# A change to a kernel

A Trainium2 kernel in Tile. Each change is traced through the code before it is run; then its result is given, and at the end why.

## The inputs

From the reference program:

~~~python
kernel_name = 'mk_flamingo_gated_d4_seqx_r8_5b54b5'
~~~

The reference program's inputs, by name, type and shape:

~~~text
x: float32 [32, 128, 128]
ctx_2048: float32 [32, 128, 256]
itok_Bx1_68_817: int32 [32, 1]
mask_BxS2_ik0: int32 [32, 128]
mask_BxS2_if0: int32 [32, 128]
g_xattn: float32 [4]
g_ffn: float32 [4]
L0_xattn_b: float32 [128]
L0_ffn_w1_w: float32 [512, 128]
L0_ffn_w1_s: float32 [512]
L0_ffn_w2_w: float32 [512, 128]
L0_ffn_w2_s: float32 [512]
L0_ffn_h1_w: float32 [512, 512]
L0_ffn_h1_s: float32 [512]
L0_ffn_h2_w: float32 [512, 512]
L0_ffn_h2_s: float32 [512]
L0_ffn_w3_w: float32 [128, 512]
L0_ffn_w3_s: float32 [128]
L1_xattn_w_qkv: float32 [384, 128]
L1_xattn_w_proj: float32 [128, 128]
L1_xattn_b_proj: float32 [128]
L1_ffn_g1: float32 [128]
L1_ffn_g2: float32 [128]
L1_ffn_w_down: float32 [128, 64]
L1_ffn_wq: float32 [64, 64]
L1_ffn_wk: float32 [64, 64]
L1_ffn_wv: float32 [64, 64]
L1_ffn_w_up: float32 [64, 128]
L1_ffn_router_w: float32 [128, 8]
L1_ffn_w1: float32 [8, 128, 256]
L1_ffn_w2: float32 [8, 256, 128]
L1_ffn_w3: float32 [8, 128, 256]
L2_xattn_b: float32 [1]
L2_ffn_gamma: float32 [128]
L2_ffn_beta: float32 [128]
L2_ffn_Wg: float32 [8, 128]
L2_ffn_bg: float32 [8]
L2_ffn_W1: float32 [8, 512, 128]
L2_ffn_b1: float32 [8, 512]
L2_ffn_W2: float32 [8, 128, 512]
L2_ffn_b2: float32 [8, 128]
L3_xattn_W_in: float32 [128, 128]
L3_xattn_b_in: float32 [128]
L3_xattn_g_res: float32 [128]
L3_xattn_g_init: float32 [256]
L3_ffn_w_gate: float32 [512, 128]
L3_ffn_w_up: float32 [512, 128]
L3_ffn_w_down: float32 [128, 512]
~~~

## The kernel

This version passes the check below. Parts that the changes do not touch are left out, as marked.

~~~python
import math
from contextlib import ExitStack
from itertools import chain
import ml_dtypes
import numpy as np
import concourse.bass as bass
import concourse.tile as tile
from concourse import mybir
from concourse._compat import with_exitstack
F32 = mybir.dt.float32
F32R = mybir.dt.float32r
BF = mybir.dt.bfloat16
# ... lines 13 to 18 left out
P = 128
NB = 4
E = 8
SLOTS = 512
CAP = 4096
D = 128
EPS = 1e-5
MORE = (2 * CAP - E) // SLOTS
BLOCKS = E * CAP // SLOTS + MORE + 1
MAGIC = 12582912.0
class _Cols:
    def __init__(self, **widths):
        self.at, self.n = {}, 0
        for name, w in widths.items():
            self.at[name] = (self.n, w)
            self.n += w
    def __call__(self, t, name, parts=slice(None)):
        a, w = self.at[name]
        return t[parts, a : a + w]
CST = _Cols(
# ... lines 39 to 42 left out
COL = _Cols(
    s1=4, s2=4, h1s=4, h2s=4, w3s=1, g1=1, g2=1, gamma=1, beta=1, g_res=1, b=1,
)
ROW = _Cols(g_init=128, b_proj=128, b_in=128, bg=8, gates=8, b=1)
W0 = _Cols(w1=512, w2=512, h1=2048, h2=2048, w3=512)
WA = _Cols(qkv=384, proj=128, down=64, q=64, qs=64, k=64, ks=64, v=64, up=128, router=8)
# ... lines 49 to 72 left out
):
    nc = tc.nc
    B = x.shape[0]
    NG = B // NB
    cp = ctx.enter_context(tc.tile_pool(name="const", bufs=1))
    row = cp.tile([P, ROW.n], F32, name="row")
# ... lines 79 to 83 left out
    col = cp.tile([P, COL.n], F32, name="col")
# ... lines 85 to 87 left out
    dram = ctx.enter_context(tc.tile_pool(name="stacks", bufs=1, space=DRAM))
    xs = []
# ... lines 90 to 100 left out
    wa = cp.tile([P, WA.n], F32, name="wa")
# ... lines 102 to 109 left out
    ones = CST(cst, "ones")
# ... lines 111 to 113 left out
    ones_row = ones[0:1, :]
# ... lines 115 to 119 left out
    n_units_seen, n_avs = [0], [0]
    bias0 = cp.tile([P, B], F32, name="bias0")
# ... lines 122 to 124 left out
    bias2 = cp.tile([P, B], F32, name="bias2")
# ... lines 126 to 134 left out
    with tc.tile_pool(name="prep", bufs=1) as pp, tc.tile_pool(name="prep_ps", bufs=2, space=PSUM) as ppp:
        for name, bias in (("bias0", bias0), ("bias2", bias2)):
# ... lines 137 to 139 left out
            tp = ppp.tile([3 * B, P], BF, tag="tp", name=f"tp_{name}")
# ... lines 141 to 154 left out
        sq = pool.tile([P, NB, D], F32, tag="scr", name="sq")
# ... lines 156 to 159 left out
    def layernorm(pool, a, tag="y", bufs=None, halves=False):
        s = pool.tile([P, NB], F32, tag="st", name="s")
        nc.vector.tensor_reduce(s, a, AX.X, ALU.add)
        nc.vector.tensor_scalar(s, s, -1.0 / D, None, ALU.mult)
        xc = pool.tile([P, NB, D], F32, tag="scr", name="xc")
        nc.vector.tensor_tensor(xc, a, bc(s), ALU.add)
        r = rms_scale(pool, xc)
        y = pool.tile([P, NB, D], F32, tag=tag, name="y", bufs=bufs)
        if halves:
            for e in range(2):
                nc.vector.tensor_tensor(
                    y[:, :, 64 * e : 64 * (e + 1)].rearrange("p b (h d) -> p b h d", d=8),
                    xc.rearrange("p b (h e d) -> p e b h d", e=2, d=8)[:, e],
                    r[:, :, None, None].to_broadcast([P, NB, 8, 8]), ALU.mult,
                )
        else:
            nc.vector.tensor_tensor(y, xc, bc(r), ALU.mult)
        return y
    def transposed(psum, a, n=D, bufs=None):
        tp = psum.tile([P, NB, P], F32, tag="tp", name="tp", bufs=bufs)
        for b in range(NB):
            nc.tensor.transpose(tp[:n, b, :], a[:, b, :], ident)
        return tp[:n]
    def flat(a):
        return a.rearrange("p b s -> p (b s)")
    def add_gated(xg, i, res):
        nc.vector.scalar_tensor_tensor(flat(xg), flat(res), gates[:, i : i + 1], flat(xg), ALU.mult, ALU.add)
    def augmented(pool, src, H, dv, tag, engine):
        va = pool.tile([P, NB, H, dv + 1], F32, tag=tag, name=tag, bufs=3)
        engine(va[:, :, :, 0:dv], src.rearrange("p b (h d) -> p b h d", h=H))
        nc.gpsimd.memset(va[:, :, :, dv : dv + 1], 1.0)
        return va
    def parts_of(pool, src, H, name, query, scale=None):
        n = src.shape[0]
        d = n // H
        hml = pool.tile([P, 3, NB * P], BF, tag="hml", name="hml")[:n]
        whole = pool.tile([P, NB * P], F32, tag="whole", name="whole", bufs=1)[:n]
        rest = pool.tile([P, NB * P], F32, tag="rest", name="rest", bufs=1)[:n]
        if scale is None:
            nc.scalar.copy(whole, src)
        else:
            nc.scalar.mul(whole, src, scale)
        nc.gpsimd.tensor_copy(hml[:, 0], whole)
        nc.vector.tensor_tensor(rest, whole, hml[:, 0], ALU.subtract)
        nc.gpsimd.tensor_copy(hml[:, 1], rest)
        nc.vector.tensor_tensor(hml[:, 2], rest, hml[:, 1], ALU.subtract)
        if query:
            t = dram.tile([d, 3, H, NB * P], BF, name=name)
            for c in range(3):
                nc.sync.dma_start(out=t[:, c].rearrange("d h n -> h d n"), in_=hml[:, c])
        else:
            t = dram.tile([H, d, 3, 3 * NB * P], BF, name=name)
            nc.sync.dma_start(
                out=t.rearrange("h d a n -> (h d) a n"),
# ... lines 214 to 248 stand in the diff
                        out=dst.rearrange("p m b k -> p (m b k)"),
                        in_=src[:, None, :].to_broadcast([3 * self.d, 3, 4 * NB * P]),
                    )
                else:
                    src = parts.rearrange("(h e) d a (c n) -> e (d a c) h n", e=self.halves, n=NB * P)[e]
# ... lines 254 to 260 stand in the diff
                    in_=rows[:, None, :].to_broadcast([3, 4, NB * P]),
# ... lines 262 to 273 stand in the diff
                self.turn(self.AHEAD)
                next(before, None)
# ... lines 276 to 281 stand in the diff
            place = self.place.pop(0)
            ready = bool(self.afters)
            for do in to_finish + place:
                do()
            to_finish.clear()
            if len(self.todo) > ahead:
                self.todo[0][0]()
            if self.last:
                _, products, after = self.last
                products()
                if after:
# ... lines 293 to 316 stand in the diff
            if n_keys == 1:
                return [[(2 * bp, 0), (2 * bp + 1, 0)]]
            return [[(2 * bp + i, 0), (2 * bp + i, 1)] for i in range(2)]
        def product(dst, stat, mov, b, start, whole):
            n = r.halves
            for h in range(4):
                for e in range(n):
                    rows = slice(0, P if whole and e == n - 1 else 96)
# ... lines 325 to 328 left out
        def unit(u):
            state = {}
            def maxima(bp):
                if bp == 0:
                    if u not in loaded:
                        loaded[u] = r.loads(g, q, keys, u)
                    if u + 1 < n_units:
# ... lines 336 to 342 stand in the diff
                    sc = psum.tile([P, 2, 512], F32, tag="sc", name="sc", bufs=2)
                    for i, (b, c) in enumerate(halves):
                        if causal:
                            nc.tensor.matmul(
                                sc[:, i].rearrange("p (h k) -> p h k", h=4), lhsT=ident_b,
                                rhs=CBF(cbf, "causal")[:, None, :].to_broadcast([P, 4, P]),
                                start=True, stop=False, skip_group_check=True,
                            )
                        product(sc[:, i], dq, ks[c], b, not causal, False)
# ... lines 352 to 368 left out
            def placed(negp, dq):
                tp = psum.tile([48, P], BF, tag="tp", name="tpn")
                nc.tensor.transpose(tp, negp.rearrange("p c x -> p (c x)"), ident_b)
                rows = pool.tile([48, P], BF, tag="mrows", name="mrows")
                nc.vector.tensor_copy(rows, tp)
                first = 4 * (r.halves - 1)
                nc.sync.dma_start(
                    out=dq[96:99, first : first + 4].rearrange("p h b q -> p (h b) q"), in_=rows
                )
            def weights(bp):
                dq, ks = loaded[u]
                state[bp] = []
                for halves in tiles_of(bp):
# ... lines 382 to 388 stand in the diff
                        nc.gpsimd.affine_select(
                            out=heads, in_=heads, pattern=[[0, 8], [1, P]], compare_op=ALU.is_ge, fill=0.0,
                            base=0, channel_multiplier=-1,
                        )
                    state[bp].append((halves, w))
# ... lines 394 to 400 stand in the diff
                        for h in range(4):
                            nc.tensor.matmul(
                                av[32 * h : 32 * h + dv + 1, b * P : (b + 1) * P],
                                lhsT=values[c][:, b, 4 * u + h, :], rhs=w[:, i, h, :],
                                start=c == 0, stop=c == n_keys - 1,
                            )
                ot = pool.tile([P, NB, P], F32, tag="ot", name="ot", bufs=1)
                nc.scalar.copy(flat(ot), av)
                to_finish.append(lambda: normalized(ot))
            def normalized(ot):
                tp = psum.tile([P, NB, 4, 32], F32, tag="tp", name="tpo")
# ... lines 412 to 425 left out
    class Routes:
        def __init__(self, keep, name):
            self.name = name
            self.slot = keep.tile([P, NG, 2, NB], I32, name=f"slot_{name}")
            self.weight = keep.tile([P, NG, 2, NB], F32, name=f"weight_{name}")
            self.total = keep.tile([P, E], BF, name=f"total_{name}")
            nc.vector.memset(self.total, 0.0)
            self.room = by_expert.pop()
        def rows(self):
# ... lines 435 to 439 left out
        def take(self, pool, psum, g, logits, rows, gate, eps):
# ... lines 441 to 473 left out
            pos = psum.tile([P, NB, E], F32, tag="tp", name="pos")
# ... lines 475 to 500 left out
            cnt = psum.tile([E, 1], F32, tag="tp", name="cnt")
# ... lines 502 to 507 left out
            pe = psum.tile([1, 2, E], F32, tag="tp", name="pe")
# ... lines 509 to 516 left out
            row = pool.tile([1, 3, n], F32, tag="row", name="row", bufs=1)
# ... lines 518 to 527 left out
        def run(self, pool, psum, weights, cols, turned, hidden, n_f, finish):
# ... lines 529 to 539 left out
            def load(i):
                block, e = static(i) if i < E else dynamic(i - E)
                w = pool.tile([P, cols.n], F32, tag="w", name="w", bufs=3)
                nc.sync.dma_start(out=w, in_=weights[e].rearrange("o p n -> (o p) n"))
                xt = pool.tile([P, SLOTS // P, D], F32, tag="xt", name="xt", bufs=3)
                ins = nc.sync.dma_start(
                    out=xt.rearrange("p c d -> p (c d)"), in_=self.room[block].rearrange("o p n -> (o p) n")
                )
                self.apart(ins, "tiles", "no two tiles share a block")
                return block, w, xt
            def first(i):
                block, w, xt = loaded.pop(i)
                xT = pool.tile([P, SLOTS], F32, tag="xT", name="xT")
                turned(xT, flat(transposed(psum, xt)))
                return block, w, hidden(w, xT)
            def second(block, w, hid):
                y = psum.tile([P, SLOTS], F32, tag="y", name="ye", bufs=1)
                w2 = cols(w, "w2").rearrange("p (f d) -> p f d", d=D)
# ... lines 558 to 566 left out
                self.apart(ins, "tiles", "no two tiles share a block")
# ... lines 568 to 570 left out
            hid, done = first(0), None
            for i in range(n):
                if i + 2 < n:
                    loaded[i + 2] = load(i + 2)
                after = first(i + 1) if i + 1 < n else None
                if done:
                    third(*done)
                done = second(*hid)
                hid = after
            third(*done)
        def fetch(self, pool, g):
            got = pool.tile([P, 2, NB, D], F32, tag="got", name="got")
            for b in range(NB):
                for k in range(2):
                    nc.gpsimd.indirect_dma_start(
                        out=got[:, k, b, :], out_offset=None, in_=self.rows(),
                        in_offset=bass.IndirectOffsetOnAxis(ap=self.slot[:, g, k, b : b + 1], axis=0),
                    )
            return got
        def add(self, g, got):
            for b in range(NB):
                for k in range(2):
                    nc.vector.scalar_tensor_tensor(
# ... lines 594 to 609 stand in the diff
        avs = []
        for i in range(bufs):
# ... lines 612 to 618 stand in the diff
        return pool, psum
    def values_of(pool, g):
        v = pool.tile([P, NB, D], F32, tag="v", name="v")
        nc.sync.dma_start(out=v, in_=ctx_all[g * NB : (g + 1) * NB, :, D:].rearrange("b s d -> s b d"))
# ... lines 623 to 762 stand in the diff
                yield
                rot = {}
# ... lines 765 to 771 stand in the diff
                        t = pool.tile([64, NB, P], F32, tag="rt", name="rt")
                        nc.vector.tensor_tensor(
                            t, pr, CST(cst, tab + n)[0:64, None, :].to_broadcast([64, NB, P]), ALU.mult
                        )
                        ts.append(t)
                    r = flat(ts[0])
# ... lines 778 to 799 stand in the diff
                    )
                x1 = pool.tile([P, NB, D], F32, tag="x1", name="x1", bufs=1)
                nc.vector.tensor_tensor(x1, po, y, ALU.add)
                add_gated(xs[g], 5, x1)
                yield
                t = pool.tile([P, NB, D], F32, tag="ta", name="t")
                nc.vector.tensor_tensor(t, x1, bc(rms_scale(pool, x1)), ALU.mult)
# ... lines 807 to 818 stand in the diff
                nc.scalar.mul(xT, tp, COL(col, "g2"))
            def swiglu(w, xT):
                hid = pool.tile([P, 2, SLOTS], F32, tag="hid", name="hid", bufs=3)
                for f in range(2):
                    fs = slice(f * P, (f + 1) * P)
                    p1 = psum.tile([P, SLOTS], F32, tag="h", name="p1", bufs=4)
                    nc.tensor.matmul(p1, lhsT=E1(w, "w1")[:, fs], rhs=xT, start=True, stop=True)
                    p3 = psum.tile([P, SLOTS], F32, tag="h", name="p3", bufs=4)
                    nc.tensor.matmul(p3, lhsT=E1(w, "w3")[:, fs], rhs=xT, start=True, stop=True)
                    sil = pool.tile([P, SLOTS], F32, tag="sil", name="sil", bufs=3)
                    nc.scalar.activation(sil, p1, AF.Silu)
                    nc.vector.tensor_tensor(hid[:, f, :], p3, sil, ALU.mult)
                return hid
            def finish(yT, w, y):
                nc.scalar.copy(yT, y)
            routes1.run(pool, psum, e1_d, E1, turned, swiglu, 2, finish)
# ... lines 835 to 842 stand in the diff
                    gots[0] = routes1.fetch(pool, 0)
                if g + 1 < NG:
                    gots[g + 1] = routes1.fetch(pool, g + 1)
                routes1.add(g, gots.pop(g))
                y = layernorm(pool, xs[g], halves=True)
                yield
# ... lines 849 to 858 stand in the diff
                yield
                yn = layernorm(pool, y, tag="yn", bufs=2)
                add_gated(xs[g], 6, y)
                yield
                fT = pool.tile([P, NB, P], F32, tag="fT", name="fT", bufs=1)
                nc.vector.tensor_scalar(
                    flat(fT), flat(transposed(psum, yn)), COL(col, "gamma"), COL(col, "beta"), ALU.mult, ALU.add
                )
                pl = psum.tile([P, NB, 8], F32, tag="tp", name="pl")
                for b in range(NB):
                    nc.tensor.matmul(pl[:, b, :], lhsT=fT[:, b, :], rhs=wg, start=True, stop=False)
                    nc.tensor.matmul(
                        pl[:, b, :], lhsT=ones_row, rhs=ROW(row, "bg", slice(0, 1)), start=False, stop=True
# ... lines 872 to 878 stand in the diff
                nc.vector.tensor_scalar(xT, tp, COL(col, "gamma"), COL(col, "beta"), ALU.mult, ALU.add)
            def gelu(w, xT):
                hid = pool.tile([P, 4, SLOTS], F32, tag="hid", name="hid", bufs=3)
                for f in range(4):
                    ph = psum.tile([P, SLOTS], F32, tag="h", name="ph", bufs=4)
                    nc.tensor.matmul(
                        ph, lhsT=E2(w, "w1")[:, f * P : (f + 1) * P], rhs=xT, start=True, stop=True
# ... lines 886 to 891 left out
    w3 = load_weights(ctx, W3, w3_d, W3.at, "w3")
    with ExitStack() as stack:
        pool = stack.enter_context(tc.tile_pool(name="x3", bufs=2))
        psum = stack.enter_context(tc.tile_pool(name="x3_ps", bufs=2, space=PSUM))
# ... lines 896 to 905 left out
        for g in range(NG):
# ... lines 907 to 913 left out
            for b in range(NB):
                at = g * NB + b
# ... lines 916 to 918 left out
        after = routes2.fetch(pool, 0)
        for g in range(NG):
            bs = slice(g * NB, (g + 1) * NB)
            got = after
            after = routes2.fetch(pool, g + 1) if g + 1 < NG else None
# ... lines 924 to 966 left out
        stack.enter_context(nc.allow_low_precision(reason="small integers, exact in bfloat16"))
        pool, psum = mlp_pools(stack, "f3")
# ... lines 969 to 983 left out
            t = pool.tile([P, 512], F32, tag="wt", name="wt")
# ... lines 985 to 1007 left out
            tp = psum.tile([P, NB, P], BF, tag="tp", name="tpq")
# ... lines 1009 to 1021 left out
                sil = pool.tile([P, 512], F32, tag="sil", name="sil")
# ... lines 1023 to 1034 left out
                tp = psum.tile([P, 4, P], BF, tag="tp", name="tph")
# ... lines 1036 to 1045 left out
            t = pool.tile([P, NB, D], F32, tag="scr", name="t")
# ... lines 1047 to 1063 left out
    parts = dict(
        ident=np.eye(P), cosq=0.5 * cos, sinq=0.5 * sin, cosk=cos, sink=sin,
        iota_s=np.tile(p, (P, 1)), decay=decay, tri=tri, ones=np.ones((P, P)), iota_p=p[:, None],
        rev=np.tile(8 - np.arange(8), (P, 1)), room=np.tile(CAP * np.arange(E) - 1, (P, 1)),
    )
    cst = np.concatenate([np.asarray(parts[n], np.float32) for n in CST.at], axis=1)
    later = np.where(p[None, :] > p[:, None], -1e30, 0.0)
    parts = dict(
        ident=np.eye(P), ones=np.ones((P, P)),
        causal=later, tri=tri,
    )
# ... lines 1075 to 1088 left out
    row = np.concatenate([
        i["L3_xattn_g_init"][:D], i["L1_xattn_b_proj"], i["L3_xattn_b_in"], i["L2_ffn_bg"],
        i["g_xattn"], i["g_ffn"], i["L2_xattn_b"],
    ])
# ... lines 1093 to 1096 left out
        ctx_kT=ctx[:, :, :D].transpose(2, 0, 1),
# ... lines 1098 to 1103 left out
        col=pack(
            COL, s1=column(i["L0_ffn_w1_s"]), s2=column(i["L0_ffn_w2_s"]), h1s=column(i["L0_ffn_h1_s"]),
            h2s=column(i["L0_ffn_h2_s"]), w3s=column(i["L0_ffn_w3_s"]),
             g1=column(i["L1_ffn_g1"]), g2=column(i["L1_ffn_g2"]),
            gamma=column(i["L2_ffn_gamma"]), beta=column(i["L2_ffn_beta"]), g_res=column(i["L3_xattn_g_res"]),
            b=column(i["L0_xattn_b"]),
        ),
        row=row,
        w0=pack(
            W0, w1=i["L0_ffn_w1_w"].T, w2=i["L0_ffn_w2_w"].T, h1=by_chunk(i["L0_ffn_h1_w"].T),
            h2=by_chunk(i["L0_ffn_h2_w"].T), w3=by_chunk(i["L0_ffn_w3_w"].T),
        ),
        wa=pack(
            WA, qkv=i["L1_xattn_w_qkv"].T, proj=i["L1_xattn_w_proj"].T, down=i["L1_ffn_w_down"],
            q=i["L1_ffn_wq"], qs=swapped(i["L1_ffn_wq"]), k=i["L1_ffn_wk"],
            ks=swapped(i["L1_ffn_wk"]), v=i["L1_ffn_wv"], up=i["L1_ffn_w_up"], router=i["L1_ffn_router_w"],
        ),
# ... lines 1121 to 1132 left out
        w3=pack(
            W3, w_in=i["L3_xattn_W_in"].T, gate=i["L3_ffn_w_gate"].T, up=i["L3_ffn_w_up"].T,
            down=by_chunk(i["L3_ffn_w_down"].T),
        ),
        wg=i["L2_ffn_Wg"].T,
    )
def kernel(**inputs):
# ... lines 1140 to 1143 left out
    for name, a in _layout({k: np.asarray(v) for k, v in inputs.items()}).items():
        a = np.ascontiguousarray(a)
        arrays[f"in_{name}_dram"] = a
        args.append(nc.dram_tensor(f"in_{name}_dram", a.shape, mybir.dt.from_np(a.dtype), kind="ExternalInput").ap())
    args.append(nc.dram_tensor("out_0_dram", inputs["x"].shape, F32, kind="ExternalOutput").ap())
# ... lines 1149 to 1152 left out
~~~

## The check

Each version is built for the chip and then run in the instruction-level simulator with its race detector on. The run must end, and the outputs must be finite and agree with the reference within bounds. A version can fail by a data race, a semaphore race, a deadlock, NaN or inf, wrong values, a read of memory that it has not written, or a refusal by the build. The simulator fills memory that was never written with NaN and refuses most reads of bytes that still belong to an earlier tile. Tile gives a tile its slot at its first write; tiles of one tag take their slots in the order in which the code first writes them, while other ready work may be reordered; a deadlock over slots is found when the kernel is built. The race detector takes semaphore waits and drains, with what follows from them, as order. Queue order serves between TensorE's matmuls and transposes, except in the row-tile case below; on another engine it does not order a compute instruction's write after an earlier compute instruction's read, whatever the distance. It also counts as data races, when nothing orders them, two engines on one PSUM bank and 32-partition quadrant, reads included; two matmuls from different row tiles of one tiling mode into one bank and quadrant; and two Pool instructions in which different Q7 cores both read or both write the same 16 partitions, the cores being counted from each operand's start partition. A wait on an engine's compute instruction covers its earlier compute instructions. Most reads of SBUF or PSUM bytes last written under another tensor's name are refused, padding included.

## Change 1, to the kernel above

~~~diff
--- before.py
+++ after.py
@@ -214,35 +214,38 @@
                 in_=hml.rearrange("p c n -> p (c n)")[:, None, :].to_broadcast([n, 3, 3 * NB * P]),
             )
         return t
+    class Slots:
+        def __init__(self, pool, name, n, blocks=4, ones=(96, 99)):
+            self.at, self.tiles, self.readied = 0, [], {}
+            for i in range(n):
+                t = pool.tile([P, blocks, NB, P], BF, name=f"stack_{name}{i}", bufs=1)
+                eng = nc.vector if i % 2 == 0 else nc.gpsimd
+                rows = t.rearrange("p m b k -> p (m b k)")
+                eng.memset(rows, 0.0)
+                if ones:
+                    eng.memset(rows[ones[0] : ones[1]], 1.0)
+                self.tiles.append(t)
+        def ready(self, rows, value):
+            for i in range(len(self.tiles)):
+                self.readied.setdefault(i, []).append((rows, value))
+        def take(self):
+            i = self.at % len(self.tiles)
+            self.at += 1
+            for rows, value in self.readied.pop(i, []):
+                nc.gpsimd.memset(self.tiles[i].rearrange("p m b k -> p (m b k)")[rows], value)
+            return self.tiles[i]
     class Stacks:
-        N = 5
-        def __init__(self, pool, psum, avs, H, d, n_keys, bias=None):
-            self.pool, self.psum, self.avs, self.bias = pool, psum, avs, bias
+        def __init__(self, H, d, queries, keys, bias=None):
+            self.bias, self.slots = bias, [queries] + keys
             self.H, self.halves = H, max(1, d // 8)
             self.d = d // self.halves
-            self.blocks = 4 * self.halves
-            self.slots, self.ahead = {}, {}
-            for n in ["q"] + [f"k{i}" for i in range(n_keys)]:
-                tiles = []
-                for i in range(self.N):
-                    t = pool.tile([P, self.blocks, NB, P], BF, name=f"stack_{n}{i}", bufs=1)
-                    eng = nc.vector if i % 2 == 0 else nc.gpsimd
-                    rows = t.rearrange("p m b k -> p (m b k)")
-                    eng.memset(rows, 0.0)
-                    if n == "q" and bias:
-                        eng.memset(rows[64:96], 1.0)
-                    if n != "q":
-                        eng.memset(rows[96:99], 1.0)
-                    tiles.append(t)
-                self.slots[n] = [0, tiles]
+            self.ahead = {}
         def load(self, n, parts, at, group):
-            slot = self.slots[n]
-            t = slot[1][slot[0] % self.N]
-            slot[0] += 1
+            t = self.slots[n].take()
             heads = slice(0, 9 * self.d)
             for e in range(self.halves):
                 dst = t[heads, 4 * e : 4 * (e + 1)]
-                if n == "q":
+                if n == 0:
                     first = (self.H * e + 4 * at) * NB * P
                     src = parts.rearrange("d c h n -> (d c) (h n)")[:, first : first + 4 * NB * P]
                     nc.sync.dma_start(
@@ -254,7 +257,7 @@
                     nc.sync.dma_start(
                         out=dst.rearrange("p m b k -> p m (b k)"), in_=src[:, 4 * at : 4 * (at + 1)]
                     )
-            if n != "q" and self.bias:
+            if n and self.bias:
                 rows = bias_rows[self.bias][:, group * NB * P : (group + 1) * NB * P]
                 nc.sync.dma_start(
                     out=t[72:75, 0:4].rearrange("p m b k -> p m (b k)"),
@@ -262,12 +265,12 @@
                 )
             return t
         def loads(self, group, q, keys, at):
-            return self.load("q", q, at, group), [self.load(f"k{i}", k, at, group) for i, k in enumerate(keys)]
+            return self.load(0, q, at, group), [self.load(i + 1, k, at, group) for i, k in enumerate(keys)]
     to_place, to_finish = [], []
     class Pipe:
-        AHEAD = 5
+        AHEAD = 4
         def __init__(self):
-            self.todo, self.last, self.afters, self.place = [], None, [], [[], []]
+            self.todo, self.last, self.afters, self.place, self.fill = [], None, [], [[]], []
         def run(self, parts, before, after):
             for weights, products in parts:
                 self.todo.append([weights, products, None])
@@ -276,6 +279,13 @@
             self.todo[-1][2] = after
             for _ in before:
                 pass
+        @staticmethod
+        def advance(queue):
+            if queue:
+                try:
+                    next(queue[0])
+                except StopIteration:
+                    queue.pop(0)
         def turn(self, ahead):
             self.place.append(to_place[:])
             to_place.clear()
@@ -293,24 +303,23 @@
                     self.afters.append(after())
             self.last = self.todo.pop(0) if len(self.todo) > ahead else None
             if ready:
-                try:
-                    next(self.afters[0])
-                except StopIteration:
-                    self.afters.pop(0)
+                self.advance(self.afters)
+            self.advance(self.fill)
         def drain(self):
             while self.todo or self.last:
                 self.turn(0)
             for do in to_finish:
                 do()
             to_finish.clear()
-            for after in self.afters:
-                for _ in after:
-                    pass
-    def attention(r, g, q, keys, values, o, following=None, causal=False):
-        pool, psum = r.pool, r.psum
-        dv = values[0].shape[-1] - 1
+            while self.afters:
+                self.advance(self.afters)
+            while self.fill:
+                self.advance(self.fill)
+    def attention(banks, r, g, q, keys, values, o, following=None, causal=False):
+        pool, psum, avs, n_weights = banks
         n_keys = len(keys)
         n_units = r.H // 4
+        dv = values[0].shape[-1] - 1
         loaded = r.ahead
         r.ahead = {}
         def tiles_of(bp):
@@ -336,7 +345,7 @@
                         loaded[u + 1] = r.loads(g, q, keys, u + 1)
                     state["mx"] = pool.tile([P, 4, NB], F32, tag="mx", name="mx")
                 elif u == n_units - 1 and following is not None:
-                    r.ahead[0] = r.loads(g + 1, *following(), 0)
+                    following()
                 dq, ks = loaded[u]
                 mx = state["mx"]
                 for halves in tiles_of(bp):
@@ -382,7 +391,7 @@
                     sc = psum.tile([P, 2, 512], F32, tag="sc", name="sct", bufs=2)
                     for i, (b, c) in enumerate(halves):
                         product(sc[:, i], ks[c], dq, b, True, True)
-                    w = pool.tile([P, 2, 4, P], F32, tag="w", name="w", bufs=4 * n_keys)
+                    w = pool.tile([P, 2, 4, P], F32, tag="w", name="w", bufs=n_weights)
                     nc.scalar.activation(w.rearrange("p i h k -> p i (h k)"), sc, AF.Exp)
                     if causal:
                         heads = w.rearrange("p i h q -> p (i h) q")
@@ -394,7 +403,7 @@
             def products(bp):
                 if bp == 0:
                     return
-                av = r.avs[n_avs[0] % len(r.avs)]
+                av = avs[n_avs[0] % len(avs)]
                 n_avs[0] += 1
                 for halves, w in state[0] + state[1]:
                     for i, (b, c) in enumerate(halves):
@@ -594,16 +603,24 @@
                         xs[g][:, b, :], got[:, k, b, :], self.weight[:, g, k, b : b + 1], xs[g][:, b, :],
                         ALU.mult, ALU.add,
                     )
-    def attention_layer(before, attend, after):
-        for _ in before(0):
+    class Layer:
+        def __init__(self, stacks, before, given, after, causal=False):
+            self.stacks, self.before, self.given, self.after, self.causal = stacks, before, given, after, causal
+        def begin(self, g):
+            q, keys, _, _ = self.given(g)
+            self.stacks.ahead[0] = self.stacks.loads(g, q, keys, 0)
+    def attend(pipe, banks, jobs):
+        layer, g = jobs[0]
+        for _ in layer.before(g):
             pass
-        pipe = Pipe()
-        for g in range(NG):
-            pipe.run(attend(g), before(g + 1) if g + 1 < NG else iter(()), lambda g=g: after(g))
+        for i, (layer, g) in enumerate(jobs):
+            then, n = jobs[i + 1] if i + 1 < len(jobs) else (None, None)
+            parts = attention(
+                banks, layer.stacks, g, *layer.given(g), (lambda: then.begin(n)) if then else None, layer.causal
+            )
+            pipe.run(parts, then.before(n) if then else iter(()), lambda layer=layer, g=g: layer.after(g))
         pipe.drain()
-    def following(at, g, keys):
-        return (lambda: (at[g + 1][0], keys(g + 1))) if g + 1 < NG else None
-    def attention_pools(stack, name, bufs=2):
+    def attention_pools(stack, name, bufs, n_weights):
         pool = stack.enter_context(tc.tile_pool(name=name, bufs=2))
         stack.enter_context(nc.allow_low_precision(reason="exact parts"))
         psum = stack.enter_context(tc.tile_pool(name=f"{name}_ps", bufs=bufs, space=PSUM))
@@ -612,7 +629,7 @@
             av = psum.tile([P, 512], F32, name=f"av{i}", bufs=1)
             nc.vector.memset(av, 0.0)
             avs.append(av)
-        return pool, psum, avs
+        return pool, psum, avs, n_weights
     def mlp_pools(stack, name):
         pool = stack.enter_context(tc.tile_pool(name=name, bufs=2))
         psum = stack.enter_context(tc.tile_pool(name=f"{name}_ps", bufs=2, space=PSUM))
@@ -623,140 +640,153 @@
         return v
     ctx_keys = []
     by_expert = [dram.tile([BLOCKS, P, SLOTS // P * D], F32, name=f"by_expert{i}") for i in range(2)]
+    routes1 = Routes(cp, "r1")
     with ExitStack() as stack:
         w0 = load_weights(stack, W0, w0_d, W0.at, "w0")
-        pool, psum, avs = attention_pools(stack, "a0", 1)
+        banks = attention_pools(stack, "s1", 1, 8)
+        pool = banks[0]
         mlp = stack.enter_context(tc.tile_pool(name="f0", bufs=1))
         psum_h = stack.enter_context(tc.tile_pool(name="f0_ps", bufs=2, space=PSUM))
-        stacks = Stacks(pool, psum, avs, 16, 8, 1, "bias0")
-        at0 = {}
-        h1 = W0(w0, "h1").rearrange("p (c o) -> p c o", c=4)
-        h2 = W0(w0, "h2").rearrange("p (c o) -> p c o", c=4)
-        w3 = W0(w0, "w3").rearrange("p (c o) -> p c o", c=4)
-        zeros = mlp.tile([P, SLOTS // P * D], F32, name="zeros")
-        nc.gpsimd.memset(zeros, 0.0)
-        clear = [(t, n) for t in by_expert for n in range(0, BLOCKS, 4)]
-        def before(g):
-            y = layernorm(pool, xs[g])
-            kT = pool.tile([P, NB * P], F32, tag="kT", name="kT", bufs=1)
-            nc.sync.dma_start(out=kT, in_=ctx_kT[:, g * NB : (g + 1) * NB, :])
-            yield
-            q = parts_of(pool, flat(transposed(psum, y)), 16, f"q0_{g}", True, 8 ** -0.5)
-            k = parts_of(pool, kT, 16, f"k0_{g}", False)
-            ctx_keys.append(k)
-            va = augmented(pool, values_of(pool, g), 16, 8, "va", nc.gpsimd.tensor_copy)
-            o = pool.tile([P, NB, D], F32, tag="o", name="o", bufs=3)
-            at0[g] = q, k, va, o
-        def attend(g):
-            q, k, va, o = at0[g]
-            return attention(stacks, g, q, [k], [va], o, following(at0, g, lambda n: [at0[n][1]]))
-        def cleared():
-            if clear:
-                t, n = clear.pop(0)
-                nc.sync.dma_start(
-                    out=t[n : n + 4].rearrange("n p m -> p n m"),
-                    in_=zeros[:, None, :].to_broadcast([P, 4, SLOTS // P * D]),
-                )
-        def after(g):
-            add_gated(xs[g], 0, at0.pop(g)[-1])
-            y = layernorm(pool, xs[g])
-            yield
-            xT = mlp.tile([P, NB * P], F32, tag="xT", name="xT")
-            nc.vector.tensor_copy(xT, flat(transposed(psum, y)))
-            h = mlp.tile([P, 4, 512], F32, tag="h", name="h", bufs=3)
-            for f in range(4):
-                fs = slice(f * P, (f + 1) * P)
-                p1 = psum_h.tile([P, 512], F32, tag="h", name="p1")
-                nc.tensor.matmul(p1, lhsT=W0(w0, "w1")[:, fs], rhs=xT, start=True, stop=True)
-                p2 = psum_h.tile([P, 512], F32, tag="h", name="p2")
-                nc.tensor.matmul(p2, lhsT=W0(w0, "w2")[:, fs], rhs=xT, start=True, stop=True)
-                sil = mlp.tile([P, 512], F32, tag="sil", name="sil", bufs=2)
-                nc.scalar.activation(sil, p1, AF.Silu, scale=COL(col, "s1")[:, f : f + 1])
-                nc.vector.scalar_tensor_tensor(
-                    h[:, f, :], p2, COL(col, "s2")[:, f : f + 1], sil, ALU.mult, ALU.mult
-                )
-                if f % 2:
-                    cleared()
-                    yield
-            for wt, sc in ((h1, "h1s"), (h2, "h2s")):
-                hn = mlp.tile([P, 4, 512], F32, tag="h", name="hn", bufs=3)
+        class psum:
+            @staticmethod
+            def tile(shape, dtype, tag=None, name=None, bufs=None):
+                return psum_h.tile(shape, dtype, tag="h", name=name)
+        pipe = Pipe()
+        queries = Slots(pool, "q", 4, ones=(64, 96))
+        keys0, keys1 = Slots(pool, "k", 4), Slots(pool, "l", 4)
+        def layer0():
+            stacks = Stacks(16, 8, queries, [keys0], "bias0")
+            at = {}
+            h1 = W0(w0, "h1").rearrange("p (c o) -> p c o", c=4)
+            h2 = W0(w0, "h2").rearrange("p (c o) -> p c o", c=4)
+            w3 = W0(w0, "w3").rearrange("p (c o) -> p c o", c=4)
+            zeros = mlp.tile([P, SLOTS // P * D], F32, name="zeros")
+            nc.gpsimd.memset(zeros, 0.0)
+            clear = [(t, n) for t in by_expert for n in range(0, BLOCKS, 4)]
+            def cleared():
+                if clear:
+                    t, n = clear.pop(0)
+                    nc.sync.dma_start(
+                        out=t[n : n + 4].rearrange("n p m -> p n m"),
+                        in_=zeros[:, None, :].to_broadcast([P, 4, SLOTS // P * D]),
+                    )
+            def before(g):
+                y = layernorm(pool, xs[g])
+                kT = pool.tile([P, NB * P], F32, tag="xT", name="kT", bufs=1)
+                nc.sync.dma_start(out=kT, in_=ctx_kT[:, g * NB : (g + 1) * NB, :])
+                yield
+                q = parts_of(pool, flat(transposed(psum, y)), 16, f"q0_{g}", True, 8 ** -0.5)
+                k = parts_of(pool, kT, 16, f"k0_{g}", False)
+                ctx_keys.append(k)
+                va = augmented(pool, values_of(pool, g), 16, 8, "va", nc.gpsimd.tensor_copy)
+                o = pool.tile([P, NB, D], F32, tag="o", name="o", bufs=3)
+                at[g] = q, [k], [va], o
+            def mlp0(g):
+                y = layernorm(pool, xs[g])
+                yield
+                xT = mlp.tile([P, NB * P], F32, tag="xT", name="xT")
+                nc.vector.tensor_copy(xT, flat(transposed(psum, y)))
+                h = mlp.tile([P, 4, 512], F32, tag="h", name="h", bufs=3)
                 for f in range(4):
-                    ph = psum_h.tile([P, 512], F32, tag="h", name="ph")
-                    for c in range(4):
-                        nc.tensor.matmul(
-                            ph, lhsT=wt[:, c, f * P : (f + 1) * P], rhs=h[:, c, :], start=c == 0, stop=c == 3
-                        )
-                    nc.scalar.activation(hn[:, f, :], ph, AF.Gelu, scale=COL(col, sc)[:, f : f + 1])
+                    fs = slice(f * P, (f + 1) * P)
+                    p1 = psum_h.tile([P, 512], F32, tag="h", name="p1")
+                    nc.tensor.matmul(p1, lhsT=W0(w0, "w1")[:, fs], rhs=xT, start=True, stop=True)
+                    p2 = psum_h.tile([P, 512], F32, tag="h", name="p2")
+                    nc.tensor.matmul(p2, lhsT=W0(w0, "w2")[:, fs], rhs=xT, start=True, stop=True)
+                    sil = mlp.tile([P, 512], F32, tag="sil", name="sil", bufs=2)
+                    nc.scalar.activation(sil, p1, AF.Silu, scale=COL(col, "s1")[:, f : f + 1])
+                    nc.vector.scalar_tensor_tensor(
+                        h[:, f, :], p2, COL(col, "s2")[:, f : f + 1], sil, ALU.mult, ALU.mult
+                    )
                     if f % 2:
                         cleared()
                         yield
-                h = hn
-            po = psum_h.tile([P, NB * P], F32, tag="h", name="po")
-            for c in range(4):
-                nc.tensor.matmul(po, lhsT=w3[:, c, :], rhs=h[:, c, :], start=c == 0, stop=c == 3)
-            t = mlp.tile([P, NB, P], F32, tag="t", name="t")
-            nc.scalar.mul(flat(t), po, COL(col, "w3s"))
-            add_gated(xs[g], 4, transposed(psum, t))
-        attention_layer(before, attend, after)
-        while clear:
-            cleared()
-    with ExitStack() as stack:
-        pool, psum, avs = attention_pools(stack, "a1")
-        stacks = Stacks(pool, psum, avs, 16, 8, 2)
-        qkv = WA(wa, "qkv")
-        at1 = {}
-        def before(g):
-            y = layernorm(pool, xs[g], bufs=1)
-            yield
-            xT = pool.tile([P, NB, P], F32, tag="xT", name="xT", bufs=1)
-            nc.scalar.copy(xT, transposed(psum, y))
-            yield
-            pq = psum.tile([P, NB, P], F32, tag="tp", name="pq")
-            nc.tensor.matmul(flat(pq), lhsT=qkv[:, 0:128], rhs=flat(xT), start=True, stop=True)
-            q = parts_of(pool, flat(pq), 16, f"q1_{g}", True, 8 ** -0.5)
-            pk = psum.tile([P, NB, P], F32, tag="tp", name="pk")
-            nc.tensor.matmul(flat(pk), lhsT=qkv[:, 128:256], rhs=flat(xT), start=True, stop=True)
-            k = parts_of(pool, flat(pk), 16, f"k1_{g}", False)
-            yield
-            pv = psum.tile([P, NB, D], F32, tag="tp", name="pv")
-            for b in range(NB):
-                nc.tensor.matmul(pv[:, b, :], lhsT=xT[:, b, :], rhs=qkv[:, 256:384], start=True, stop=True)
-            va = augmented(pool, pv, 16, 8, "va", nc.scalar.copy)
-            vc = augmented(pool, values_of(pool, g), 16, 8, "vc", nc.gpsimd.tensor_copy)
-            o = pool.tile([P, NB, D], F32, tag="o", name="o", bufs=3)
-            at1[g] = q, k, va, vc, o
-        def attend(g):
-            q, k, va, vc, o = at1[g]
-            return attention(stacks, g, q, [ctx_keys[g], k], [vc, va], o, following(at1, g, lambda n: [ctx_keys[n], at1[n][1]]))
-        def after(g):
-            o = at1.pop(g)[-1]
-            oT = pool.tile([P, NB, P], F32, tag="oT", name="oT", bufs=1)
-            nc.scalar.copy(oT, transposed(psum, o))
-            yield
-            po = psum.tile([P, NB, D], F32, tag="tp", name="po")
-            for b in range(NB):
-                nc.tensor.matmul(po[:, b, :], lhsT=oT[:, b, :], rhs=WA(wa, "proj"), start=True, stop=False)
-                nc.tensor.matmul(
-                    po[:, b, :], lhsT=ones_row, rhs=ROW(row, "b_proj", slice(0, 1)), start=False, stop=True
-                )
-            add_gated(xs[g], 1, po)
-            yield
-        attention_layer(before, attend, after)
-    routes1 = Routes(cp, "r1")
-    with ExitStack() as outer:
-        with ExitStack() as stack:
-            pool, psum, avs = attention_pools(stack, "a1f")
-            stacks = Stacks(pool, psum, avs, 16, 4, 1)
-            at1f = {}
+                for wt, sc in ((h1, "h1s"), (h2, "h2s")):
+                    hn = mlp.tile([P, 4, 512], F32, tag="h", name="hn", bufs=3)
+                    for f in range(4):
+                        ph = psum_h.tile([P, 512], F32, tag="h", name="ph")
+                        for c in range(4):
+                            nc.tensor.matmul(
+                                ph, lhsT=wt[:, c, f * P : (f + 1) * P], rhs=h[:, c, :], start=c == 0, stop=c == 3
+                            )
+                        nc.scalar.activation(hn[:, f, :], ph, AF.Gelu, scale=COL(col, sc)[:, f : f + 1])
+                        cleared()
+                        yield
+                    h = hn
+                po = psum_h.tile([P, NB * P], F32, tag="h", name="po")
+                for c in range(4):
+                    nc.tensor.matmul(po, lhsT=w3[:, c, :], rhs=h[:, c, :], start=c == 0, stop=c == 3)
+                t = mlp.tile([P, NB, P], F32, tag="t", name="t")
+                nc.scalar.mul(flat(t), po, COL(col, "w3s"))
+                add_gated(xs[g], 4, transposed(psum, t))
+                done.add(g)
+            def after(g):
+                add_gated(xs[g], 0, at.pop(g)[-1])
+                pipe.fill.append(mlp0(g))
+                yield
+            return Layer(stacks, before, lambda g: at[g], after)
+        done = set()
+        def layer1():
+            stacks = Stacks(16, 8, queries, [keys0, keys1])
+            qkv = WA(wa, "qkv")
+            at = {}
             def before(g):
-                y = layernorm(pool, xs[g], bufs=3)
+                if g == 0:
+                    queries.ready(slice(64, 96), 0.0)
+                while g not in done:
+                    pipe.advance(pipe.fill)
+                y = layernorm(pool, xs[g])
+                yield
+                xT = pool.tile([P, NB, P], F32, tag="xT", name="xT", bufs=1)
+                nc.scalar.copy(xT, transposed(psum, y))
+                yield
+                pq = psum.tile([P, NB, P], F32, name="pq")
+                nc.tensor.matmul(flat(pq), lhsT=qkv[:, 0:128], rhs=flat(xT), start=True, stop=True)
+                q = parts_of(pool, flat(pq), 16, f"q1_{g}", True, 8 ** -0.5)
+                yield
+                pk = psum.tile([P, NB, P], F32, name="pk")
+                nc.tensor.matmul(flat(pk), lhsT=qkv[:, 128:256], rhs=flat(xT), start=True, stop=True)
+                k = parts_of(pool, flat(pk), 16, f"k1_{g}", False)
+                yield
+                pv = psum.tile([P, NB, D], F32, name="pv")
+                for b in range(NB):
+                    nc.tensor.matmul(pv[:, b, :], lhsT=xT[:, b, :], rhs=qkv[:, 256:384], start=True, stop=True)
+                va = augmented(pool, pv, 16, 8, "va", nc.scalar.copy)
+                vc = augmented(pool, values_of(pool, g), 16, 8, "vc", nc.gpsimd.tensor_copy)
+                o = pool.tile([P, NB, D], F32, tag="o", name="o", bufs=3)
+                at[g] = q, [ctx_keys[g], k], [vc, va], o
+            def after(g):
+                o = at.pop(g)[-1]
+                oT = pool.tile([P, NB, P], F32, tag="oT", name="oT", bufs=1)
+                nc.scalar.copy(oT, transposed(psum, o))
+                yield
+                po = psum.tile([P, NB, D], F32, name="po")
+                for b in range(NB):
+                    nc.tensor.matmul(po[:, b, :], lhsT=oT[:, b, :], rhs=WA(wa, "proj"), start=True, stop=False)
+                    nc.tensor.matmul(
+                        po[:, b, :], lhsT=ones_row, rhs=ROW(row, "b_proj", slice(0, 1)), start=False, stop=True
+                    )
+                add_gated(xs[g], 1, po)
+                done.add(8 + g)
+                yield
+            return Layer(stacks, before, lambda g: at[g], after)
+        def layer1f():
+            stacks = Stacks(16, 4, queries, [keys1])
+            at = {}
+            def before(g):
+                if g == 0:
+                    keys1.ready(slice(32, 64), 0.0)
+                    keys1.ready(slice(64, 96), 0.0)
+                while 8 + g not in done:
+                    pipe.advance(pipe.afters)
+                y = layernorm(pool, xs[g], tag="yf", bufs=3)
                 yield
                 h = pool.tile([P, NB, D], F32, tag="scr", name="h")
                 nc.vector.tensor_tensor(h, y, bc(rms_scale(pool, y)), ALU.mult)
                 yield
                 hT = pool.tile([P, NB, P], F32, tag="scr", name="hT")
                 nc.scalar.mul(hT, transposed(psum, h), COL(col, "g1"))
-                pc = psum.tile([P, NB, P], F32, tag="tp", name="pc")
+                pc = psum.tile([P, NB, P], F32, name="pc")
                 nc.tensor.matmul(flat(pc)[0:64], lhsT=WA(wa, "down"), rhs=flat(hT), start=True, stop=True)
                 cT = pool.tile([64, NB, P], F32, tag="cT", name="cT", bufs=1)
                 nc.scalar.copy(cT, pc[0:64])
@@ -765,7 +795,7 @@
                 for n in "qk":
                     ts = []
                     for wn, tab in ((n, "cos"), (n + "s", "sin")):
-                        pr = psum.tile([P, NB, P], F32, tag="tp", name="pr")[0:64]
+                        pr = psum.tile([P, NB, P], F32, name="pr")[0:64]
                         nc.tensor.matmul(
                             flat(pr), lhsT=WA(wa, wn, slice(0, 64)), rhs=flat(cT), start=True, stop=True
                         )
@@ -778,22 +808,19 @@
                     nc.gpsimd.tensor_tensor(r, flat(ts[0]), flat(ts[1]), ALU.add)
                     rot[n] = parts_of(pool, r, 16, f"{n}1f_{g}", n == "q")
                     yield
-                pv = psum.tile([P, NB, P], F32, tag="tp", name="pv")
+                pv = psum.tile([P, NB, P], F32, name="pv")
                 for b in range(NB):
                     nc.tensor.matmul(
                         pv[:, b, 0:64], lhsT=cT[:, b, :], rhs=WA(wa, "v", slice(0, 64)), start=True, stop=True
                     )
                 va = augmented(pool, pv[:, :, 0:64], 16, 4, "va", nc.scalar.copy)
                 o = pool.tile([P, NB, 64], F32, tag="o", name="o", bufs=3)
-                at1f[g] = rot["q"], rot["k"], va, o, y
-            def attend(g):
-                q, k, va, o, _ = at1f[g]
-                return attention(stacks, g, q, [k], [va], o, following(at1f, g, lambda n: [at1f[n][1]]), causal=True)
+                at[g] = rot["q"], [rot["k"]], [va], o, y
             def after(g):
-                _, _, _, o, y = at1f.pop(g)
+                _, _, _, o, y = at.pop(g)
                 oT = pool.tile([64, NB, P], F32, tag="oT", name="oT", bufs=1)
                 nc.scalar.copy(oT, transposed(psum, o, 64))
-                po = psum.tile([P, NB, D], F32, tag="tp", name="po")
+                po = psum.tile([P, NB, D], F32, name="po")
                 for b in range(NB):
                     nc.tensor.matmul(
                         po[:, b, :], lhsT=oT[:, b, :], rhs=WA(wa, "up", slice(0, 64)), start=True, stop=True
@@ -807,12 +834,15 @@
                 yield
                 tT = pool.tile([P, NB, P], F32, tag="tT", name="tT", bufs=1)
                 nc.scalar.mul(tT, transposed(psum, t), COL(col, "g2"))
-                pl = psum.tile([P, NB, 8], F32, tag="tp", name="pl")
+                pl = psum.tile([P, NB, 8], F32, name="pl")
                 for b in range(NB):
                     nc.tensor.matmul(pl[:, b, :], lhsT=tT[:, b, :], rhs=WA(wa, "router"), start=True, stop=True)
                 routes1.take(pool, psum, g, pl, t, 5, 0.0)
                 yield
-            attention_layer(before, attend, after)
+            return Layer(stacks, before, lambda g: at[g][:4], after, causal=True)
+        layers = layer0(), layer1(), layer1f()
+        attend(pipe, banks, [(layer, g) for layer in layers for g in range(NG)])
+    with ExitStack() as outer:
         with ExitStack() as stack:
             pool, psum = mlp_pools(stack, "f1")
             def turned(xT, tp):
@@ -835,8 +865,12 @@
     routes2 = Routes(cp, "r2")
     with ExitStack() as outer:
         with ExitStack() as stack:
-            pool, psum, avs = attention_pools(stack, "a2")
-            stacks = Stacks(pool, psum, avs, 8, 16, 1, "bias2")
+            banks = attention_pools(stack, "a2", 2, 4)
+            pool, psum, _, _ = banks
+            pipe = Pipe()
+            stacks = Stacks(
+                8, 16, Slots(pool, "q2", 4, 8, (64, 96)), [Slots(pool, "k2", 4, 8)], "bias2"
+            )
             at2, gots = {}, {}
             def before(g):
                 if g == 0:
@@ -849,10 +883,7 @@
                 q = parts_of(pool, flat(transposed(psum, y)), 16, f"q2_{g}", True, 0.25)
                 va = augmented(pool, values_of(pool, g), 8, 16, "va", nc.gpsimd.tensor_copy)
                 o = pool.tile([P, NB, D], F32, tag="o", name="o", bufs=3)
-                at2[g] = q, va, o
-            def attend(g):
-                q, va, o = at2[g]
-                return attention(stacks, g, q, [ctx_keys[g]], [va], o, following(at2, g, lambda n: [ctx_keys[n]]))
+                at2[g] = q, [ctx_keys[g]], [va], o
             def after(g):
                 add_gated(xs[g], 2, at2.pop(g)[-1])
                 y = layernorm(pool, xs[g], tag="y2", bufs=1)
@@ -872,7 +903,7 @@
                     )
                 routes2.take(pool, psum, g, pl, yn, 6, 1e-8)
                 yield
-            attention_layer(before, attend, after)
+            attend(pipe, banks, [(Layer(stacks, before, lambda g: at2[g], after), g) for g in range(NG)])
         with ExitStack() as stack:
             pool, psum = mlp_pools(stack, "f2")
             def turned(xT, tp):
~~~

### Trace

1. Hunks in order.
 - `Slots` is new: n tiles `[P, blocks, NB, P]` BF, with `ready` queueing memsets that `take` pops per slot. `Stacks` now takes its slots from outside.
 - `load`/`loads` use integer indices. `AHEAD` goes 5 to 4, `place` starts as `[[]]`, and `fill` and `advance` are new.
 - `attention` takes `banks`; tag `w` gets `bufs=n_weights`; `following()` now starts the next job's loads.
 - `Layer` and `attend` chain jobs across layers. `attention_pools` gains `n_weights`.
 - Layers 0, 1 and 1f share pool `s1`, one `w0` load, pool `f0`, and `queries`, `keys0`, `keys1`. Their small PSUM tiles go to tag `h` of `f0_ps`.
 - Layer 2 gets its own `Slots` of 8 blocks, 4 query and 4 key, and 4 `w` buffers.

2. Slot lifetime. Sixteen heads give `n_units = 4`, two parts per unit. When part 2u is generated and unit u+1 is loaded, at most four parts (2u-4 to 2u-1) remain in `todo`. Units u-2, u-1, u and u+1 are live, which is four slots. The slot taken belonged to u-3, whose weights are already issued. At part 7, `begin` takes the fifth load; parts 3 to 6 wait, so units 1, 2, 3 and the new one are live. Four slots suffice.

3. Placement. With `[[]]`, `turn` appends the current list and pops the previous turn's. A unit's placement, queued at part 2u+1, is issued at turn 2u+2; weights of part 2u come at turn 2u+4. `place` is executed in `turn` ahead of `self.todo[0][0]()`, so rows 96:99 are written first. The drain keeps that order.

4. Can `while g not in done` spin forever? `MORE = (2 * CAP - E) // SLOTS` with CAP 4096 fits 4096 tokens, so B = 32 and NG = 8, agreeing with `done.add(8 + g)`. Layer 1's `before(0)` runs in job 7. Layer 0's `after(0)` started in job 1 and put `mlp0(0)` into `fill`. Advancing `fill` completes it. For layer 1 group 7 the call falls in job 14, after layer 0's last `after` in job 8. The loops end. Layer 1f's `before(0)` in job 15 likewise finds `after(0)` of layer 1 begun in job 9.

5. Clearing of `by_expert`. BLOCKS = 64 + 15 + 1 = 80, so 40 chunks. Each `mlp0` calls `cleared` 2 + 8 = 10 times, 80 in total. The removed final loop is not missed.

6. PSUM. `s1_ps`: `sc` takes two slots of two banks (4), `tp` 1, `av0` 1. `f0_ps` tag `h` takes 2. The sum is 8 banks. It fits.

7. SBUF growth is large: three layers' tags now coexist with `w0` and `f0`. Pool `s1`, bytes per partition, default bufs 2:
 - stacks: 4*4*128*2 = 4096, times 12 = 49152
 - `w`: 2*4*128*4 = 4096, times 8 = 32768
 - `hml` 3072*2 = 6144; `whole` and `rest` 4096
 - `scr` 4096; `y` 4096; `yf` 3*2048 = 6144
 - `xT` (kT shares it) 2048; `ot` 2048; `oT` 2048; `o` 6144
 - `va` and `vc`: 4*16*9*4 = 2304, times 3, times 2 = 13824
 - `v` 4096; `cT` 2048; `rt` 4096
 - `x1` 2048; `ta` 4096; `tT` 2048
 Running: 49152 + 32768 = 81920; + 10240 = 92160; + 14336 = 106496; + 12288 = 118784; + 13824 = 132608; + 10240 = 142848; + 8192 = 151040. `mrows` and the tiles of `take` are not counted.

8. Pool `f0` (bufs 1): `zeros` 2048, `xT` 2048, `h` 8192*3 = 24576, `sil` 4096, `t` 2048, making 34816. `W0` has 512+512+2048+2048+512 = 5632 columns. Its loader is left out; at four bytes per column, as the `wa` tile has, it is 22528. Sum: 151040 + 34816 + 22528 = 208384.

9. Constants: `wa` has 384+128+64+64*5+128+8 = 1032 columns, 4128 bytes. `row` has 401 columns, 1604 bytes. The sum is 214116. The groups `xs[g]` are operands of Vector instructions as `[P, NB, D]` fp32; their allocation is left out, but eight at 2048 bytes make 16384, giving 230500. `cst`, `cbf`, `col`, `bias0` and `bias2` come on top.

10. Limit: the Trainium skill's SBUF size section gives 224 KiB active less 16 KiB of descriptor scratch, about 208 KiB = 212992 bytes. The sum passes it by about 17 KiB, and exceeds even 229376. Could the old kernel have been this full? Its `a0` held 10 stacks (40960) and four `w` (16384), with none of `yf`, `vc`, `cT`, `rt`, `x1`, `ta`, `tT`; it had room for `w0` and `f0`. Layers 1 and 1f ran after `w0` and `f0` were closed. Now `load_weights(stack, ...)` and `mlp` stay open in the same `ExitStack` until `attend` ends. Tags of one pool keep their own slots unless placed with `offset=`, which this kernel does not use, so the tags that only layer 1f uses do not reuse layer 0's bytes.

11. Values, in case space were found. `keys1.ready(slice(32, 64), 0.0)` is called in layer 1f's `before(0)`, after part 0 of layer 1's last job, which already took unit 1. Units 2 and 3 of layer 1 then pop the memsets of slots 2 and 3, and their loads refill rows 0:72. Layer 1f units 0 and 1 pop slots 0 and 1; its unit 2 takes slot 2 with nothing queued and loads only rows 0:36. Rows 36:72 hold layer 1 keys, and the `queries` slot holds layer 1 queries there. `product` contracts rows 0:96, so finite wrong scores enter. `queries.ready(slice(64, 96), 0.0)` likewise wipes the ones in rows 72:75 for layer 0's last units 2 and 3, losing `bias0`.

12. Two faults stand. The wrong values of step 11 need a run. The space total of steps 7 to 10 is met at the build, before any run, and rests on printed shapes plus `w0` and `xs` at four bytes. The forecast is that the build refuses the kernel for lack of SBUF; if it fitted, wrong values would follow.

Verdict before the run: the build refuses it (chance of passing: 3 in 100).

### Result

The version was refused by the build.

~~~text
ValueError: Not enough space for pool "f0" with 34 kb per partition, max_allocated=0 in MemoryType.SB. There was 6.1875 kb per partition left
  Pool allocated at kernel.py:648
  line 1181, in kernel: tile_flamingo_gated(tc, *args)
~~~

## Trying a fix

Steps 7 to 11 found both faults. Pool "f0" asks 34 kb with 6.1875 kb left, so 27.8125 kb must be freed while the layers stay chained: `h` needs two tiles, `w` six, and some tags can share slots. Step 11's early `ready` calls have to move into `begin`, after the previous layer's last ordinary take.

~~~diff
--- before.py
+++ after.py
@@ -193,5 +193,5 @@
         n = src.shape[0]
         d = n // H
-        hml = pool.tile([P, 3, NB * P], BF, tag="hml", name="hml")[:n]
+        hml = pool.tile([P, 3, NB * P], BF, tag="hml", name="hml", bufs=1)[:n]
         whole = pool.tile([P, NB * P], F32, tag="whole", name="whole", bufs=1)[:n]
         rest = pool.tile([P, NB * P], F32, tag="rest", name="rest", bufs=1)[:n]
@@ -240,5 +240,5 @@
             self.H, self.halves = H, max(1, d // 8)
             self.d = d // self.halves
-            self.ahead = {}
+            self.ahead, self.reset = {}, []
         def load(self, n, parts, at, group):
             t = self.slots[n].take()
@@ -608,4 +608,7 @@
             self.stacks, self.before, self.given, self.after, self.causal = stacks, before, given, after, causal
         def begin(self, g):
+            while self.stacks.reset:
+                slots, rows = self.stacks.reset.pop(0)
+                slots.ready(rows, 0.0)
             q, keys, _, _ = self.given(g)
             self.stacks.ahead[0] = self.stacks.loads(g, q, keys, 0)
@@ -644,5 +647,5 @@
     with ExitStack() as stack:
         w0 = load_weights(stack, W0, w0_d, W0.at, "w0")
-        banks = attention_pools(stack, "s1", 1, 8)
+        banks = attention_pools(stack, "s1", 1, 6)
         pool = banks[0]
         mlp = stack.enter_context(tc.tile_pool(name="f0", bufs=1))
@@ -687,5 +690,5 @@
                 xT = mlp.tile([P, NB * P], F32, tag="xT", name="xT")
                 nc.vector.tensor_copy(xT, flat(transposed(psum, y)))
-                h = mlp.tile([P, 4, 512], F32, tag="h", name="h", bufs=3)
+                h = mlp.tile([P, 4, 512], F32, tag="h", name="h", bufs=2)
                 for f in range(4):
                     fs = slice(f * P, (f + 1) * P)
@@ -703,5 +706,5 @@
                         yield
                 for wt, sc in ((h1, "h1s"), (h2, "h2s")):
-                    hn = mlp.tile([P, 4, 512], F32, tag="h", name="hn", bufs=3)
+                    hn = mlp.tile([P, 4, 512], F32, tag="h", name="hn", bufs=2)
                     for f in range(4):
                         ph = psum_h.tile([P, 512], F32, tag="h", name="ph")
@@ -729,9 +732,8 @@
         def layer1():
             stacks = Stacks(16, 8, queries, [keys0, keys1])
+            stacks.reset.append((queries, slice(64, 96)))
             qkv = WA(wa, "qkv")
             at = {}
             def before(g):
-                if g == 0:
-                    queries.ready(slice(64, 96), 0.0)
                 while g not in done:
                     pipe.advance(pipe.fill)
@@ -773,9 +775,8 @@
         def layer1f():
             stacks = Stacks(16, 4, queries, [keys1])
+            stacks.reset.append((keys1, slice(32, 64)))
+            stacks.reset.append((keys1, slice(64, 96)))
             at = {}
             def before(g):
-                if g == 0:
-                    keys1.ready(slice(32, 64), 0.0)
-                    keys1.ready(slice(64, 96), 0.0)
                 while 8 + g not in done:
                     pipe.advance(pipe.afters)
@@ -789,5 +790,5 @@
                 pc = psum.tile([P, NB, P], F32, name="pc")
                 nc.tensor.matmul(flat(pc)[0:64], lhsT=WA(wa, "down"), rhs=flat(hT), start=True, stop=True)
-                cT = pool.tile([64, NB, P], F32, tag="cT", name="cT", bufs=1)
+                cT = pool.tile([64, NB, P], F32, tag="xT", name="cT", bufs=1)
                 nc.scalar.copy(cT, pc[0:64])
                 yield
@@ -800,5 +801,5 @@
                             flat(pr), lhsT=WA(wa, wn, slice(0, 64)), rhs=flat(cT), start=True, stop=True
                         )
-                        t = pool.tile([64, NB, P], F32, tag="rt", name="rt")
+                        t = pool.tile([64, NB, P], F32, tag="scr", name="rt")
                         nc.vector.tensor_tensor(
                             t, pr, CST(cst, tab + n)[0:64, None, :].to_broadcast([64, NB, P]), ALU.mult
@@ -830,8 +831,8 @@
                 add_gated(xs[g], 5, x1)
                 yield
-                t = pool.tile([P, NB, D], F32, tag="ta", name="t")
+                t = pool.tile([P, NB, D], F32, tag="ta", name="t", bufs=1)
                 nc.vector.tensor_tensor(t, x1, bc(rms_scale(pool, x1)), ALU.mult)
                 yield
-                tT = pool.tile([P, NB, P], F32, tag="tT", name="tT", bufs=1)
+                tT = pool.tile([P, NB, P], F32, tag="oT", name="tT", bufs=1)
                 nc.scalar.mul(tT, transposed(psum, t), COL(col, "g2"))
                 pl = psum.tile([P, NB, 8], F32, name="pl")
~~~

Bytes freed: `h` 8192, `w` 8192, `rt` 4096, `hml` 3072, and `ta`, `cT`, `tT` 2048 each, together 29696 against the 28480 missing; 1216 remain. Six `w` hold four of one unit and two of the next. Resets queued in `begin` reach slots 0 to 3 only for the new layer. The risk is a slot deadlock through a left-out use of `scr`, or a value fault hidden so far; both look less likely than a pass. Chance of passing: 72 in 100.

The patched version produced NaN or inf.

~~~text
NonfiniteError: by_expert1_141 has 4864 nan elements, 7.421875%
~~~

### A second try, on top of the first

The first fault is gone: pool "f0" fits and the run starts. Another fault, which it hid, now shows. The message gives `by_expert1` 4864 NaN elements, 7.421875% of 65536, one block: 38 rows of 128, likely the unfilled ones. `Routes.__init__` runs `by_expert.pop()`, so `Routes(cp, "r1")` removes `by_expert1` from the list. The change moved that line ahead of layer 0, whose `clear` is built later from `by_expert` and now names `by_expert0` alone, 20 chunks, not the 40 of step 5. `by_expert1` keeps never-written rows, which `load` reads. The repair must clear the popped tensor too. `clear` is the place, since `layer1f` still needs `routes1` before `attend`.

~~~diff
--- before.py
+++ after.py
@@ -666,5 +666,5 @@
             zeros = mlp.tile([P, SLOTS // P * D], F32, name="zeros")
             nc.gpsimd.memset(zeros, 0.0)
-            clear = [(t, n) for t in by_expert for n in range(0, BLOCKS, 4)]
+            clear = [(t, n) for t in [routes1.room] + by_expert for n in range(0, BLOCKS, 4)]
             def cleared():
                 if clear:
~~~

The list now has `by_expert1` first and `by_expert0` second, 40 chunks. Ten calls in each `mlp0` finish them in four groups, well before `layer1f` scatters, if NG is 8 as step 4 argues. No SBUF is added. What remains is the risk of wrong values or a race in the chained layers that the stop at the NaN kept from showing, since the outputs have not been compared yet. Chance of passing: 85 in 100.

The patched version passed the check.

The pass shows that the freed bytes and the 40-chunk `clear` together suffice; the moved resets, the six `w` and the shared tags were not tested alone, and the patched version was not run on a chip. The patch cures both faults met and keeps the merged layers. It gives up buffers of `h`, `w`, `hml` and `ta`, and the separate slots of `cT`, `rt` and `tT`. The 4864 elements make 38 rows of 128 elements, out of the 512 such rows of a block, not 38 out of 128 rows. That they are the unfilled ones was marked as likely.

## Why change 1 failed

The space fault is the one that steps 7 to 10 found: pools open together must fit one partition, a rule that the message bears out, and the roughly 208 KiB limit is in the Trainium skill's SBUF page. Before the change `a0`, `w0` and `f0` closed together before `a1` and `a1f` opened.

The second fault is one of list order. A table must be zeroed before `load` reads whole blocks of it, since the scatter fills only the routed rows. A list that a constructor pops is shorter for whoever reads it afterwards. In the passing kernel layer 0 built `clear` before `Routes(cp, "r1")` popped, so both tables were in the list. The calls of `cleared()` in `after` worked it off, and the final `while clear:` loop would have taken whatever was left.

On a chip. The build refuses this version, so no program exists and nothing reaches a chip.

The trace in hindsight. The forecast of a refusal was right. Steps 7 to 10 decided it, and step 8's 34816 for `f0` is the message's 34 kb exactly. They rested on left-out lines for `w0` and `xs`.

Step 5 is false: "so 40 chunks". In the failing version `clear` holds 20, because `by_expert.pop()` has already run, and the first try's run stopped on the table that was left out. Step 12's "Two faults stand" is therefore false as well: there are three, and the first try's "found both faults" left this one out.

Step 11's fault was never run alone: the first try had already moved the `ready` calls into `begin`. Step 4 inferred B = 32 from `CAP`; the input list's `x: float32 [32, 128, 128]` gives it.

To carry over. When a change merges phases that had their own pools into one, add up in bytes all tags and pools now open together. When it moves a constructor earlier, check what that constructor pops from a shared list, such as `by_expert`, before others read the list.
